# A change to a kernel

A Trainium2 kernel in raw Bass. Each change is traced through the code before it is run; then its result is given, and at the end why.

## The inputs

The reference program's inputs, by name, type and shape:

~~~text
L0_attn_x: float32 [4, 512, 128]
L0_attn_W_dq: float32 [64, 128]
L0_attn_W_uq: float32 [128, 64]
L0_attn_W_dkv: float32 [64, 128]
L0_attn_W_uk: float32 [128, 64]
L0_attn_W_uv: float32 [128, 64]
L0_attn_W_o: float32 [128, 128]
L0_ffn_router_w: float32 [128, 8]
L0_ffn_w0_kernel: float32 [8, 128, 688]
L0_ffn_w1_kernel: float32 [8, 128, 688]
L0_ffn_wo_kernel: float32 [8, 688, 128]
L1_attn_Wq: float32 [128, 128]
L1_attn_Wk: float32 [128, 128]
L1_attn_Wv: float32 [128, 128]
L1_attn_Wo: float32 [128, 128]
L1_attn_bo: float32 [128]
L1_ffn_Wr1: float32 [128, 32]
L1_ffn_br1: float32 [32]
L1_ffn_Wr2: float32 [32, 8]
L1_ffn_br2: float32 [8]
L1_ffn_Ws1: float32 [128, 512]
L1_ffn_bs1: float32 [512]
L1_ffn_Ws2: float32 [512, 128]
L1_ffn_bs2: float32 [128]
L1_ffn_We1: float32 [8, 128, 512]
L1_ffn_be1: float32 [8, 512]
L1_ffn_We2: float32 [8, 512, 128]
L1_ffn_be2: float32 [8, 128]
~~~

## The kernel

This version passes the check below. Parts that the changes do not touch are left out, as marked.

~~~python
from contextlib import ExitStack
import concourse.bass as bass
from concourse import mybir
F32 = mybir.dt.float32
F32R = mybir.dt.float32r
F16 = mybir.dt.float16
U32 = mybir.dt.uint32
I32 = mybir.dt.int32
BF16 = mybir.dt.bfloat16
ALU = mybir.AluOpType
ACT = mybir.ActivationFunctionType
AX = mybir.AxisListType.X
P = 128
BATCH, SEQ, C = 4, 512, 128
TOK = BATCH * SEQ
TILES = TOK // P
QT = SEQ // P
BLOCKS = TOK // 512
EPS = 1e-5
G, E = 8, 8
GTOK = TOK // G
CAP = (int(2.0 * GTOK / E) + 3) // 4 * 4
HID0 = 688
HCH = -(-HID0 // P)
HP = 8 * -(-HID0 // (8 * HCH))
HSZ = [min(HP, HID0 - HP * c) for c in range(HCH)]
SLOTS = E * CAP
# ... lines 28 to 31 left out
TURN = [2, 4]
# ... lines 33 to 35 left out
ICH = HID1 // P
E1 = E + 1
RH = C // 4
RING = 8
# ... lines 40 to 60 stand in the diff
KVL = 64
QUADS = NH // 4
UNITS = BATCH * QUADS
# ... lines 64 to 83 left out
CONST_AT = {}
# ... lines 85 to 131 left out
def program(nc, a, const, out):
    ctx = ExitStack()
    with ctx:
# ... lines 135 to 138 left out
        def over(name, under, skip, shape, dt):
            return nc.alloc_sbuf_tensor_at(name, shape, dt, offset=where[under] + skip)
# ... lines 141 to 145 left out
        def const_part(name, rows=P):
            lo, hi = CONST_AT[name]
            return K[0:rows, lo:hi]
        IDENT, IOTA = const_part("ident"), const_part("iota")
# ... lines 150 to 158 left out
        normed = sb("normed", [P, 2 * TOK])
# ... lines 160 to 171 left out
        lg, ex, raw, eq, key, m1, rest, m2, place = [te("r_" + n) for n in
# ... lines 173 to 180 left out
        at = [(2 * HID0 + HCH * C) * n for n in range(2)]
# ... lines 182 to 185 left out
        cmb = sb("cmb", [P, 4, SLOTS])
# ... lines 187 to 191 left out
        ei = sb("ei", [P, E, G, CAP])
        eo = sb("eo", [P, G, E, CAP])
# ... lines 194 to 210 left out
        ei_l = over("ei_low", "d1", 0, [P, E, G, CAP], F32R)
        u1h = over("u1_high", "aarena", 0, [P, E1, HID1], F32R)
        d1h = over("d1_high", "warena", 0, [P, E1, ICH, C], F32R)
        eo_f = eo[:, :, :, :].rearrange("p g e c -> p (g e c)")
        h1 = eo_f[0:RH + 1, 0:TOK]
# ... lines 216 to 218 left out
        hid_h = over("hid_high", "wide", 0, [P, RING, 512], F32R)
        hid_f = over("hid_full", "wide", 4 * RING * 512, [P, RING, 512], F32)
        hid_l = over("hid_low", "wide", 4 * RING * 512, [P, RING, 512], F32R)
        ei_f = ei[:, :, :, :].rearrange("p e g c -> p (e g c)")
        shared_t = cmb[:, :, :]
# ... lines 224 to 235 stand in the diff
        spare_dl = [over(f"spare_dl{n}", u, o + 6144, [P, ICH, C], F32R) for n, (u, o) in enumerate(spare_at)]
        m_b = sb("m_b", [P, TILES + 1, E], BF16)
        pos_f, a_f, b_f = [sb(n, [P, PAIRS1]) for n in ("pos_f", "a_f", "b_f")]
        pos_u, a_u, b_u = [sb(n, [P, PAIRS1], U32) for n in ("pos_u", "a_u", "b_u")]
        idx_u = sb("idx_u", [P, TABLE], U32)
        spares, spare_from, spare_to, spare_off = [sb(n, [P, E]) for n in ("spares", "spare_from", "spare_to", "spare_off")]
        pre = sb("pre", [P, E, E])
        spare_m, spare_m2 = [sb(n, [P, SPARE, E]) for n in ("spare_m", "spare_m2")]
        spare_w = sb("spare_w", [P, SPARE, ICH, E])
        spare_f = sb("spare_f", [P, SPARE])
        spare_e = sb("spare_e", [P, SPARE], I32)
        be1o = sb("be1o", [P, SPARE, ICH])
        be2o = sb("be2o", [P, SPARE])
        xn_d = nc.dram_tensor("xn_d", (TOK, C), F32).ap()
        y_d = nc.dram_tensor("y_d", ((STATIC + SPARE) * SLOTS1, C), F32).ap()
        awk, at = {}, 0
# ... lines 252 to 293 left out
        B = [pairs[n // 2][:, n % 2, :] for n in range(8)]
# ... lines 295 to 310 left out
        prep_ps, prep_sb = sem("prep_ps"), sem("prep_sb")
        ln = sems("ln", "var std xn xt_ps xt xl")
        split_h, split_l, d1_in = sem("split_h"), sem("split_l"), sem("d1_in")
# ... lines 314 to 320 stand in the diff
              sems("f1", F1), sems("at1", MX)]
        PH.append(dict(PH[3]))
        for half, s in enumerate(PH):
            s["half"] = half
            s["split"] = {3: 0, 5: 1}.get(half)
            s["pass"] = {0: 0, 2: 1}.get(half)
# ... lines 327 to 340 stand in the diff
            k4 = kvT_t[:, slot, 0, :, :].unsqueeze(1).to_broadcast([P, n, HD, NH])
            return prod[:, slot % 2, :].rearrange("p (q d k) -> p q d k", q=NH, d=HD)[:, q0:q1, :, :], q4, k4
        def expert_weights(n):
# ... lines 344 to 346 left out
            if which == "up":
# ... lines 348 to 356 left out
        def _(sp):
            sp.dma_start(IDENT, const[:, 0:P]).then_inc(ident_in, 16)
# ... lines 359 to 369 left out
            sp.dma_start(be1_rows[0:E * ICH, :], a[f1 + "be1"].rearrange("e (c p) -> (e c) p", p=P)).then_inc(aw_in, 16)
            sp.dma_start(be1_rows[E * ICH:E1 * ICH, :], a[f1 + "bs1"].rearrange("(c p) -> c p", p=P)).then_inc(aw_in, 16)
# ... lines 372 to 386 left out
            def experts(s):
# ... lines 388 to 390 left out
                with sp.Fori(0, E // 2 - 1) as i:
                    for n in range(2):
                        sp.wait_ge(s["up"], HCH * (2 * i + n + 1))
                        load_up(n, 2 * i + n + 2)
                        sp.wait_ge(s["down"], 2 * i + n + 1)
# ... lines 396 to 412 left out
            def mixture1(s):
# ... lines 414 to 417 left out
                def spare_weights(i):
                    r = i % SPARE_RING
                    e = sp.value_load(spare_e[0:1, i:i + 1], min_val=0, max_val=E - 1)
                    for dst, src in ((spare_uh, u1h), (spare_ul, u1l)):
                        sp.dma_start(dst[r][:, :].bitcast(F32), src[:, bass.ds(e, 1), :].rearrange("p e h -> p (e h)").bitcast(F32))\
                          .then_inc(s[f"sw{r}"], 16)
                    for dst, src in ((spare_dh, d1h), (spare_dl, d1l)):
                        sp.dma_start(dst[r][:, :, :].rearrange("p c o -> p (c o)").bitcast(F32),
                                     src[:, bass.ds(e, 1), :, :].rearrange("p e c o -> p (e c o)").bitcast(F32))\
                          .then_inc(s[f"sw{r}"], 16)
                def y_rows(v):
                    sp.wait_ge(s["taken"], n1(s, "taken", BLOCKS + v + 1))
                    rows = slice(SLOTS1 * TILE_ORDER[v], SLOTS1 * (TILE_ORDER[v] + 1))
                    sp.dma_start(y_d[rows, :].rearrange("(s p) c -> p s c", p=P), y_t[:, v % 2, :, :])\
                      .then_inc(s[f"y_out{v % 2}"], 16)
                sp.wait_ge(s["spare"], n1(s, "spare", 1))
                sp.wait_ge(s["xn_out"], n1(s, "xn_out", 16 * BLOCKS))
                sp.wait_ge(ln["xt_ps"], BLOCKS * (s["half"] + 1))
# ... lines 436 to 441 stand in the diff
                    done = spare_of(BLOCKS + v)
                    if done is not None and done + SPARE_RING < SPARE:
                        sp.wait_ge(s["down"], n1(s, "down", BLOCKS + v + 1))
                        spare_weights(done + SPARE_RING)
# ... lines 446 to 450 left out
            sp.wait_ge(PH[0]["down"], E)
            experts(PH[2])
            sp.wait_ge(PH[2]["up"], HCH * E)
# ... lines 454 to 465 left out
        def _(pool):
# ... lines 467 to 472 left out
            def token_low(s):
                for q in range(BLOCKS):
                    pool.wait_ge(mx0["xh"], BLOCKS * s["pass"] + q + 1)
# ... lines 476 to 479 left out
            def first_low(s):
                pool.wait_ge(mx0["gates"], s["pass"] + 1)
                pool.wait_ge(mx0["wh"], SPLITS0 * (E * s["pass"] + 1))
                pool.tensor_tensor(w_l[0][:, :, :], w_f[0], w_h[:, :, :].bitcast(F32), ALU.subtract).then_inc(mx0["wl"], SPLITS0)
            def low_parts(s):
                def pair(i, last=False):
                    for n in range(2):
                        e = E * s["pass"] + 2 * i + n
                        for k, (rows, c) in enumerate(((HP, slice(0, HCH - 1)), (HSZ[-1], slice(HCH - 1, HCH)))):
                            pool.wait_ge(mx0["oh"], 2 * e + k + 1)
                            pool.tensor_tensor(wo_l[n][0:rows, c, :], wo_s[n][0:rows, c, :], wo_h[0:rows, n, c, :].bitcast(F32),
                                               ALU.subtract).then_inc(mx0["ol"], 1)
                        if n == 0 and s["pass"] == 1:
                            pool.tensor_tensor(u1l[:, bass.ds(i, 1), :], u1[:, bass.ds(i, 1), :],
                                               u1h[:, bass.ds(i, 1), :].bitcast(F32), ALU.subtract).then_inc(split_l, 1)
                        if not (last and n == 1):
                            gate(4 * i + 2 * n + 2, 1 - n)
                            for k, hc in enumerate(SPLIT_AT.values()):
                                pool.wait_ge(mx0["wh"], SPLITS0 * (e + 1) + k + 1)
                                pool.tensor_tensor(w_l[1 - n][:, :, hc], w_f[1 - n][:, :, hc], w_h[:, :, hc].bitcast(F32),
                                                   ALU.subtract).then_inc(mx0["wl"], 1)
                def gate(t, half):
                    rows = wide_r[:, bass.ds(t, 2), :].bitcast(F32).rearrange("p t (e c) -> p t e c", e=E)
                    dst = cmb[:, 2 * half:2 * half + 2, :].rearrange("p t (e c) -> p t e c", e=E)
                    pool.tensor_tensor(dst, rows, rest[:, bass.ds(t, 2), :].unsqueeze(3).to_broadcast([P, 2, E, CAP]), ALU.mult)\
                        .then_inc(mx0["cmb"], 1)
# ... lines 506 to 559 left out
            def bias_row(s):
                pool.wait_ge(ln["xt"], BLOCKS * s["half"] + 1)
                pool.memset(h1[RH:RH + 1, :], 1.0).then_inc(s["ones_row"], 1)
            def split_weights():
                for n in range(EARLY, SPLITS):
                    full, hi, lo = expert_weights(n)
# ... lines 566 to 569 left out
                    pool.tensor_tensor(lo, full, hi.bitcast(F32), ALU.subtract).then_inc(split_l, 1)
                pool.wait_ge(split_l, SPLITS)
            def mixture1(s):
                bias_row(s)
                for k in range(POOL_UNITS * ICH):
                    pool.wait_ge(s["silu"], n1(s, "silu", k + 1))
                    pool.tensor_tensor(hid_l[:, k % RING, :], hid_f[:, k % RING, :],
                                       hid_h[:, k % RING, :].bitcast(F32), ALU.subtract).then_inc(s["rest_s"], 1)
# ... lines 578 to 590 stand in the diff
                    if g >= 4:
                        pool.wait_ge(s["got"], n1(s, "got", g - 3))
                    for n in range(4):
                        col = TILES * (n % 2) + 2 * g + n // 2
                        pool.indirect_dma_start(yk[:, g % 4, n, :], None, y_d[:, :],
                                                bass.IndirectOffsetOnAxis(ap=pos_u[:, col:col + 1], axis=0))\
# ... lines 597 to 609 left out
        def _(act):
# ... lines 611 to 616 left out
            def norm(s):
                for q in range(4):
                    act.wait_ge(ln["xt_ps"], BLOCKS * s["half"] + q + 1)
                    dst = XT if s["split"] is None else XTH
                    act.activation(dst[:, 512 * q:512 * q + 512], B[q % 2], ACT.Copy).then_inc(ln["xt"], 1)
            def high_weights(first, last):
                for n in range(first, last):
                    full, hi, _ = expert_weights(n)
                    if n == FIRST_DOWN:
                        act.wait_ge(d1_in, 16 * E1)
                    act.activation(hi, full, ACT.Copy).then_inc(split_h, 1)
            def take(k):
                dst, rows, cols = prepared[k]
                act.wait_ge(prep_ps, k + 1)
                src = B[k % 2][0:rows, 0:cols]
                if k in repeated:
                    src = src.rearrange("p (h d) -> p h d", h=NH).unsqueeze(2).to_broadcast([P, NH, 3, HD])
                act.activation(dst, src, ACT.Copy).then_inc(prep_sb, 1)
            def mixture0(s, first):
                norm(s)
                for q in range(BLOCKS):
                    act.wait_ge(ln["xn"], TILES * s["half"] + 4 * q + 4)
                    act.activation(XNH[:, 4 * q:4 * q + 4, :], XN[:, 4 * q:4 * q + 4, :], ACT.Copy).then_inc(mx0["xh"], 1)
# ... lines 640 to 648 left out
                act.activation(w_h[:, :, :], w_f[0], ACT.Copy).then_inc(mx0["wh"], SPLITS0)
# ... lines 650 to 657 left out
                act.sem_inc(s["eo"], 2)
                def outputs(i, n):
                    act.wait_ge(s["down"], 2 * i + n + 1)
                    act.activation(eo[:, :, bass.ds(2 * i + n, 1), :].rearrange("p g e c -> p g (e c)"),
                                   B[DOWN0[n]].rearrange("p (g c) -> p g c", g=G), ACT.Copy).then_inc(s["eo"], 1)
                def high(c, i, n, first, last):
                    if c < 2:
# ... lines 665 to 667 left out
                        act.activation(wo_h[0:rows, n, cc, :], wo_s[n][0:rows, cc, :], ACT.Copy).then_inc(mx0["oh"], 1)
                    elif c == 2 and not (first and n == 0):
                        outputs(i if n else i - 1, 1 - n)
                    elif c in SPLIT_AT and not (last and n == 1):
# ... lines 672 to 674 left out
                        act.activation(w_h[:, :, hc], w_f[1 - n][:, :, hc], ACT.Copy).then_inc(mx0["wh"], 1)
                def pair(i, first=False, last=False):
                    for n in range(2):
                        for c in range(HCH):
                            m = HSZ[c]
                            k = 2 * HCH * i + HCH * n + c
                            ring = (HCH * n + c) % RING0
                            act.wait_ge(s["up"], k + 1)
                            act.activation(hid0_f[0:m, ring, :], B[c % 2][0:m, :], ACT.Gelu_apprx_tanh).then_inc(s["gelu"], 1)
                            high(c, i, n, first, last)
                            act.wait_ge(s["hid"], k + 3)
                            act.activation(hid0_h[0:m, ring, :], hid0_f[0:m, ring, :], ACT.Copy).then_inc(mx0["hh"], 1)
# ... lines 687 to 700 left out
            def mixture1(s):
                norm(s)
                for q in range(BLOCKS):
                    act.wait_ge(s["h1_ps"], n1(s, "h1_ps", q + 1))
                    act.activation(h1[0:RH, 512 * q:512 * q + 512], B[4 + q % 2][0:RH, :], ACT.Relu,
                                   bias=br1c[:, 0:1]).then_inc(s["h1"], 1)
                act.wait_ge(s["shifted"], n1(s, "shifted", 1))
                act.activation(gates_p, lg[:, :, :], ACT.Exp).then_inc(s["ex"], 1)
                def bias(w, c):
                    i = spare_of(w)
                    return be1c[:, static_of(w), c:c + 1] if i is None else be1o[:, i, c:c + 1]
                def hidden(w, c):
                    k = ICH * w + c
                    ring = k % RING
# ... lines 715 to 732 stand in the diff
                    if w > 0:
                        shared(w - 1)
                    if w == 1:
                        act.wait_ge(s["dlt"], n1(s, "dlt", 1))
                        act.activation(e2t[:, :], e2t[:, :], ACT.Tanh, scale=0.25).then_inc(s["tanh"], 1)
                shared(BLOCKS - 1)
                inputs(BLOCKS)
# ... lines 740 to 747 stand in the diff
            def attention(s):
                norm(s)
                def hi(n, k):
# ... lines 751 to 753 left out
                    act.activation(qk_hi[:, k, :], B[projected(n)], ACT.Identity, bias=(K_ONE if k else 0.0)).then_inc(s["a_hi"], 1)
# ... lines 755 to 759 left out
                def step(u, j, base, do):
                    n = base
                    for x in range(8):
# ... lines 763 to 770 left out
                        if x == 1 and "o" in do:
                            act.wait_ge(s["pv"], u)
                            act.activation(osb, B[7], ACT.Copy).then_inc(s["os"], 1)
# ... lines 774 to 792 left out
                act.activation(osb, B[7], ACT.Copy).then_inc(s["os"], 1)
                norm_std(TILES - QT, TILES)
            def mixing(s):
# ... lines 796 to 808 left out
                def turned(b):
                    act.wait_ge(s["ot_ps"], b + 1)
                    act.activation(o_T[:, :], B[6], ACT.Copy).then_inc(s["ot"], 1)
# ... lines 812 to 840 left out
        def _(dve):
# ... lines 842 to 853 left out
            parts = 0
# ... lines 855 to 870 left out
            def norm(s):
                for q in range(BLOCKS):
                    dve.wait_ge(ln["xt"], BLOCKS * s["half"] + q + 1)
                    cols = slice(512 * q, 512 * q + 512)
                    dve.tensor_tensor(XTL[:, cols], B[q % 2], XTH[:, cols].bitcast(F32), ALU.subtract)\
                       .then_inc(ln["xl"], 1)
            def softmax(s, lps, ex, raw, ready=1):
                dve.wait_ge(s["logits"], ready)
                ch.step(dve.tensor_reduce(top[:, :], lps, AX, ALU.max))
                dve.tensor_tensor(lg[:, :, :], lps, bc(top[:, :]), ALU.subtract).then_inc(s["shifted"], 1)
# ... lines 881 to 894 left out
            def mixture0(s, first):
# ... lines 896 to 918 left out
                dve.tensor_tensor(place_p, place[:, :, :], key[:, :, :], ALU.add).then_inc(mx0["gates"], 1)
                dve.wait_ge(mx0["gates"], s["pass"] + 1)
                def gate_table():
                    ch.step(dve.tensor_tensor(m1[:, :, :], m1[:, :, :], bc(gate1[:, :]), ALU.mult))
                    ch.step(dve.tensor_tensor(m2[:, :, :], m2[:, :, :], bc(gate2[:, :]), ALU.mult))
                    dve.tensor_tensor(rest[:, :, :], m1[:, :, :], m2[:, :, :], ALU.add).then_inc(mx0["gt"], 1)
# ... lines 925 to 930 left out
                with dve.Fori(0, E // 2) as i:
                    for n in range(2):
                        for c in range(HCH):
                            m = HSZ[c]
                            k = 2 * HCH * i + HCH * n + c
                            ring = (HCH * n + c) % RING0
# ... lines 937 to 940 left out
                            dve.tensor_tensor(hid0_l[0:m, ring, :], hid0_f[0:m, ring, :], hid0_h[0:m, ring, :].bitcast(F32),
                                              ALU.subtract).then_inc(mx0["rest"], 1)
                            if c in TURN:
                                at = 4 * i + 2 * n + TURN.index(c)
                                dve.wait_ge(s["ct_ps"], at + 1)
                                dve.tensor_copy(wide[:, bass.ds(at, 1), :].rearrange("p t s -> p (t s)"), B[5 + TURN.index(c)])\
                                   .then_inc(s["ct"], 1)
                for q in range(BLOCKS):
                    add_half(s, q, B[OUT0[q]])
                    if q > 0:
                        norm_apply(4 * q - 4, 4 * q, parts)
                    norm_stats(4 * q, 4 * q + 4)
                norm_apply(TILES - 4, TILES, parts)
            def add_half(s, q, ps):
                dve.wait_ge(s["out"], q + 1)
                xq = X[:, 4 * q:4 * q + 4, :].rearrange("p t c -> p (t c)")
                ins = dve.scalar_tensor_tensor(xq, ps, 0.5, xq, ALU.mult, ALU.add)
# ... lines 958 to 960 left out
                const_part(n) for n in "cols token e_slots spare_slots e_id spare_id".split()]
            BELOW = const_part("below").rearrange("p (e f) -> p e f", f=E)
            def places1(s):
# ... lines 964 to 970 stand in the diff
                ch.step(dve.scalar_tensor_tensor(spare_off[:, :], spare_from[:, :], float(SLOTS1), SPARE_SLOTS, ALU.mult, ALU.add))
                ch.step(dve.scalar_tensor_tensor(place[:, :, :], ranks[:, 0:TILES, :], float(SLOTS1), bce(spare_off[:, :]),
                                                 ALU.is_ge, ALU.mult))
                ch.step(dve.tensor_tensor(slot, ranks[:, 0:TILES, :], place[:, :, :], ALU.add))
                ch.step(dve.tensor_tensor(slot, slot, bce(E_SLOTS), ALU.add))
                for m, at in ((m1, m1_p), (m2, m2_p)):
                    ins = dve.tensor_tensor(at, slot, m[:, :, :], ALU.mult)
                ch.step(ins)
                ch.step(dve.tensor_reduce(pos_f[:, :], m12_p, AX, ALU.add))
# ... lines 980 to 996 left out
                dve.tensor_copy(idx_u[:, :], table).then_inc(s["idx"], 1)
            def spares1(s):
# ... lines 999 to 1013 left out
                dve.tensor_reduce(be2o[:, :], spare_m[:, :, :], AX, ALU.add).then_inc(s["spare"], 1)
            def mixture1(s):
                norm(s)
                softmax(s, logits1, gates_p, gates_p, s["pass1"] + 1)
                first_max(gates_p, gate1, m1[:, :, :], key_p, key_p)
                ch.step(dve.scalar_tensor_tensor(gates_p, m1[:, :, :], -2.0, gates_p, ALU.mult, ALU.add))
                first_max(gates_p, gate2, m2[:, :, :], key_p, key_p)
                dve.tensor_tensor(m_b[:, 0:TILES, :], m1[:, :, :], m2[:, :, :], ALU.add).then_inc(s["m"], 1)
                dve.tensor_tensor(e2t[:, :], gate1[:, :], gate2[:, :], ALU.subtract).then_inc(s["dlt"], 1)
                places1(s)
                spares1(s)
                def low(w, c):
                    k = ICH * w + c
                    ring = k % RING
# ... lines 1028 to 1039 stand in the diff
                def expert_out(w):
                    dve.wait_ge(s["down"], n1(s, "down", w + 1))
                    if w - BLOCKS >= 2:
# ... lines 1043 to 1049 stand in the diff
                        xq = X[:, 4 * w:4 * w + 4, :].rearrange("p t c -> p (t c)")
                        dve.scalar_tensor_tensor(xq, B[5], 0.5, xq, ALU.mult, ALU.add).then_inc(s["taken"], 1)
                        return
# ... lines 1053 to 1088 stand in the diff
                more = s["half"] + 1 < len(PH)
                for q in range(BLOCKS):
                    for g in (2 * q, 2 * q + 1):
                        dve.wait_ge(s[f"yg{g % 4}"], n1(s, f"yg{g % 4}", 64 * (g // 4 + 1)))
                        for k, w in enumerate((w1t, w2t)):
                            for n in range(2):
                                t = 2 * g + n
                                ins = dve.scalar_tensor_tensor(X[:, t, :], yk[:, g % 4, 2 * n + k, :], w[:, t:t + 1], X[:, t, :],
                                                               ALU.mult, ALU.add)
                            if k == 0:
                                ch.step(ins)
                        ins.then_inc(s["got"], 1)
                    dve.wait_ge(s["got"], n1(s, "got", 2 * q + 2))
# ... lines 1102 to 1108 left out
            def attention(s):
# ... lines 1110 to 1115 left out
                def max_lo(n, u, j):
                    dve.wait_ge(s["nm_hi"], u + 1)
                    dve.scalar_tensor_tensor(nm[:, 1, :], B[6][0:4, :], -1.0, nm[:, 0, :].bitcast(F32),
                                             ALU.mult, ALU.subtract).then_inc(s["nm"], 1)
                    dve.wait_ge(s["nm"], u + 1)
                    dve.sem_inc(s["a_free"], 1)
                def maxima(u, j, g):
                    r, blocks = MAXIMA[g]
                    dve.wait_ge(s["mx_ps"], NMAX * u + g + 1)
                    at = 0
# ... lines 1126 to 1137 left out
                def heads_add(n, u, b, j):
# ... lines 1139 to 1142 left out
                    dve.tensor_tensor(xs, xs, o4, ALU.add).then_inc(s["heads"], 1)
# ... lines 1144 to 1263 left out
        def _(pe):
# ... lines 1265 to 1298 left out
            def parts(out, wh, wl, xh, xl, start=True, stop=True):
                pe.matmul(out, wh, xh, start=start, stop=False)
                pe.matmul(out, wh, xl, start=False, stop=False)
                return pe.matmul(out, wl, xh, start=False, stop=stop)
            def mixture0(s, first):
# ... lines 1304 to 1343 left out
                def down(i, n, c):
                    if c == 0:
                        pe.wait_ge(s["eo"], 2 * i + n + 1)
                    if c in (0, HCH - 1):
                        pe.wait_ge(mx0["ol"], 2 * (E * s["pass"] + 2 * i + n) + 1 + (c > 0))
                    pe.wait_ge(mx0["rest"], HCH * (E * s["pass"] + 2 * i + n) + c + 1)
                    m = HSZ[c]
                    ring = (HCH * n + c) % RING0
                    ins = parts(B[DOWN0[n]], wo_h[0:m, n, c, :], wo_l[n][0:m, c, :], hid0_h[0:m, ring, :], hid0_l[0:m, ring, :],
                                start=(c == 0), stop=(c == HCH - 1))
                    if c == HCH - 1:
                        ins.then_inc(s["down"], 1)
                def pair(i, first=False):
                    for n in range(2):
                        xin = [v[:, bass.ds(2 * i + n, 1), :, :].rearrange("p e g c -> p (e g c)") for v in (ei_h, ei_l)]
                        for c in range(HCH):
# ... lines 1360 to 1362 left out
                            if c % 2 == 0:
                                pe.wait_ge(mx0["wl"], SPLITS0 * (E * s["pass"] + 2 * i + n) + c // 2 + 1)
                            for k in range(2):
                                ins = parts(B[2 * k + c % 2][0:m, :], w_h[:, k, hc], w_l[n][:, k, hc], *xin)
                            ins.then_inc(s["up"], 1)
# ... lines 1368 to 1371 left out
                            if c in TURN:
                                k = TURN.index(c)
                                pe.wait_ge(mx0["cmb"], G * s["pass"] + 2 * i + n + 1)
# ... lines 1375 to 1383 left out
                pe.wait_ge(s["eo"], E + 2)
# ... lines 1385 to 1405 left out
            def mixture1(s):
                norm(s)
                pe.wait_ge(split_l, EARLY + 1)
                for q in range(BLOCKS):
                    pe.wait_ge(ln["xt"], BLOCKS * s["half"] + q + 1)
                    pe.wait_ge(ln["xl"], BLOCKS * s["split"] + q + 1)
# ... lines 1412 to 1414 left out
                    parts(B[4 + q % 2][0:RH, :], wr1_h[:, :], wr1_l[:, :], XTH[:, cols], XTL[:, cols]).then_inc(s["h1_ps"], 1)
# ... lines 1416 to 1419 left out
                ins.then_inc(s["logits"], 1)
                def inputs(w, c):
                    if w < BLOCKS:
                        cols = slice(512 * w, 512 * w + 512)
                        return XTH[:, cols], XTL[:, cols]
# ... lines 1425 to 1431 stand in the diff
                        pe.wait_ge(s["silu"], n1(s, "silu", k - ICH + 1))
                    x2 = inputs(w, c)
                    h = slice(P * c, P * c + P)
                    i = spare_of(w)
                    if i is None:
                        e = static_of(w)
                        wh, wl = u1h[:, e, h], u1l[:, e, h]
                    else:
                        r = i % SPARE_RING
# ... lines 1441 to 1447 stand in the diff
                    if c == 0 and w >= 2:
                        if w - 2 < BLOCKS:
                            pe.wait_ge(s["sh"], n1(s, "sh", w - 1))
                        else:
                            pe.wait_ge(s["ys"], n1(s, "ys", w - 1 - BLOCKS))
                    if w < POOL_UNITS:
                        pe.wait_ge(s["rest_s"], n1(s, "rest_s", k + 1))
                    else:
                        pe.wait_ge(s["rest"], n1(s, "rest", k - ICH * POOL_UNITS + 1))
                    if spare_of(w) is None:
                        e = static_of(w)
                        wh, wl = d1h[:, e, c, :], d1l[:, e, c, :]
# ... lines 1460 to 1466 stand in the diff
                    if w < BLOCKS:
                        pe.wait_ge(s["sh"], n1(s, "sh", w + 1))
                        src = shared_t[:, w, :]
                    else:
                        pe.wait_ge(s["ys"], n1(s, "ys", w - BLOCKS + 1))
# ... lines 1472 to 1489 stand in the diff
                    up(0, c)
                for c in range(ICH):
                    up(1, c)
                    down(0, c)
# ... lines 1494 to 1500 left out
                for w in range(1, BLOCKS):
                    for c in range(ICH):
                        if w + 1 < BLOCKS:
                            up(w + 1, c)
                        down(w, c)
# ... lines 1506 to 1511 left out
                for w in range(BLOCKS):
                    turn(w)
                pe.wait_ge(split_l, SPLITS)
# ... lines 1515 to 1530 stand in the diff
                for _ in range(n):
                    pe.matmul(B[7], ident_b[:, :], ident_b[:, :].unsqueeze(1).to_broadcast([P, 4, P]), start=True, stop=True)
            def attention(s):
                norm(s)
                pe.wait_ge(prep_sb, len(gives))
                pe.wait_ge(ln["xt"], BLOCKS * (s["half"] + 1))
                def project(n, b, j, k):
# ... lines 1538 to 1540 left out
                    pe.matmul(B[projected(n)], w, XT[:, bass.ds(SEQ * b, SEQ)], start=True, stop=True).then_inc(s["a_full"], 1)
# ... lines 1542 to 1553 left out
                def rows_mask(u, g):
# ... lines 1555 to 1557 left out
                    at = P * blocks[0]
# ... lines 1559 to 1561 left out
                def rows_scores(j, g):
# ... lines 1563 to 1565 left out
                    at = 0
# ... lines 1567 to 1721 left out
~~~

## The check

Each version is built for the chip and then run in the instruction-level simulator with its race detector on. The run must end, and the outputs must be finite and agree with the reference within bounds. A version can fail by a data race, a semaphore race, a deadlock, NaN or inf, wrong values, a read of memory that it has not written, or a refusal by the build. The simulator fills memory that was never written with NaN and refuses most reads of bytes that still belong to an earlier tile. The race detector takes semaphore waits and drains, with what follows from them, as order. Queue order serves between TensorE's matmuls and transposes, except in the row-tile case below; on another engine it does not order a compute instruction's write after an earlier compute instruction's read, whatever the distance. It also counts as data races, when nothing orders them, two engines on one PSUM bank and 32-partition quadrant, reads included; two matmuls from different row tiles of one tiling mode into one bank and quadrant; and two Pool instructions in which different Q7 cores both read or both write the same 16 partitions, the cores being counted from each operand's start partition. A wait on an engine's compute instruction covers its earlier compute instructions. Most reads of SBUF or PSUM bytes last written under another tensor's name are refused, padding included.

## Change 1, to the kernel above

~~~diff
--- before.py
+++ after.py
@@ -40,21 +40,25 @@
 POOL_HEADS = 4
 TOP = 2
 STATIC = E
-SPARE = E - 1
-SLOTS1 = 512
+SLOTS1 = 256
+SPARE = TOP * TOK // SLOTS1 - 1
+ROWS1 = SLOTS1 // P
+X_RING = 4
 TABLE = (STATIC + SPARE) * SLOTS1 // P
 UNITS1 = BLOCKS + STATIC + SPARE
-TILE_ORDER = [n // 2 + STATIC * (n % 2) for n in range(STATIC + SPARE)]
+TILE_ORDER = [0, 1] + [v for n in range(6) for v in (STATIC + 2 * n, STATIC + 2 * n + 1, 2 + n)] + list(range(STATIC + 12, STATIC + SPARE))
 FIRST_SPARE = BLOCKS + TILE_ORDER.index(STATIC)
 def spare_of(w):
     v = TILE_ORDER[w - BLOCKS] if w >= BLOCKS else 0
     return v - STATIC if v >= STATIC else None
 def static_of(w):
     return E if w < BLOCKS else TILE_ORDER[w - BLOCKS]
+def width(w):
+    return 512 if w < BLOCKS else SLOTS1
 PAIRS1 = TOP * TILES
 POOL_UNITS = BLOCKS
 OH_CHUNK = 8
-SPARE_RING = 3
+SPARE_RING = 4
 GROUPS1 = 8
 NH = 16
 HD = C // NH
@@ -224,12 +228,12 @@
         yk = over("y_rows", "cmb", 0, [P, 4, 4, C], F32)
         oh_b = over("slot_in", "ei", 0, [P, PAIRS1, P], F16)
         oh_a = over("slot_block", "ei", 8192, [P, PAIRS1, TABLE], F16)
-        y_t = over("y_turned", "ei", 0, [P, 2, 4, C], F32)
-        x_t = over("x_rows", "ei", 12288, [P, 3, 4, C], F32)
-        xh = over("x_high", "ei", 18432, [P, 2, 512], F32R)
-        xl = over("x_low", "ei", 22528, [P, 2, 512], F32R)
-        y_s = over("y_cols", "ei", 26624, [P, 2, 512], F32)
-        spare_at = [("normed", 0), ("normed", 4 * TOK), ("cmb", 0)]
+        y_t = over("y_turned", "ei", 0, [P, 2, ROWS1, C], F32)
+        x_t = over("x_rows", "ei", 12288, [P, X_RING, ROWS1, C], F32)
+        xh = over("x_high", "ei", 18432, [P, 3, SLOTS1], F32R)
+        xl = over("x_low", "ei", 21504, [P, 3, SLOTS1], F32R)
+        y_s = over("y_cols", "ei", 4096, [P, 2, SLOTS1], F32)
+        spare_at = [("normed", 0), ("normed", 4 * TOK), ("cmb", 0), ("eo", 8192)]
         spare_uh = [over(f"spare_uh{n}", u, o, [P, HID1], F32R) for n, (u, o) in enumerate(spare_at)]
         spare_ul = [over(f"spare_ul{n}", u, o + 2048, [P, HID1], F32R) for n, (u, o) in enumerate(spare_at)]
         spare_dh = [over(f"spare_dh{n}", u, o + 4096, [P, ICH, C], F32R) for n, (u, o) in enumerate(spare_at)]
@@ -314,7 +318,7 @@
         mx0 = sems("mx0", "xh xlo w_in0 w_in1 wo_in0 wo_in1 wh wl oh ol m1 p1 m1c p2 gates gt cmb ei el hh rest")
         F0 = ("logits shifted ex disp disp_ps up gelu hid down eo eot_ps eot ct_ps ct out x")
         F1 = ("xn_out ones_row h1_ps h1 logits shifted ex m ranked oh table idx spare dlt tanh up silu hi rest_s rest down "
-              "sh xg0 xg1 xg2 xt xh xl ys turned taken y_out0 y_out1 sw0 sw1 sw2 yg0 yg1 yg2 yg3 got x")
+              "sh xg0 xg1 xg2 xg3 xt xh xl ys turned taken y_out0 y_out1 sw0 sw1 sw2 sw3 yg0 yg1 yg2 yg3 got x")
         AT = ("v_ps v va a_full a_hi a_free mx_ps mx nm_hi nm nm_dma st exp pv os heads")
         MX = "qkv_ps qkv prod made sc_ps sub ex pv_free pv o o_out rows ot_ps ot out_ps x"
         PH = [sems("f0a", F0), sems("at0", AT), sems("f0b", F0),
@@ -327,14 +331,20 @@
             s["pass1"] = {3: 0, 5: 1}.get(half)
         PER1 = dict(xn_out=64, ones_row=1, h1_ps=4, h1=4, logits=1, shifted=1, ex=1, m=1, ranked=1, oh=PAIRS1 // OH_CHUNK, table=1, idx=1,
                     spare=1, dlt=1, tanh=1, up=ICH * UNITS1, silu=ICH * UNITS1, hi=UNITS1 - POOL_UNITS, rest_s=ICH * POOL_UNITS,
-                    rest=ICH * (UNITS1 - POOL_UNITS), down=UNITS1, sh=BLOCKS, xg0=320, xg1=320, xg2=320, xt=15, xh=15, xl=15,
-                    ys=15, turned=UNITS1, taken=UNITS1, y_out0=128, y_out1=112, sw0=192, sw1=128, sw2=128,
+                    rest=ICH * (UNITS1 - POOL_UNITS), down=UNITS1, sh=BLOCKS, xt=STATIC + SPARE, xh=STATIC + SPARE, xl=STATIC + SPARE,
+                    ys=STATIC + SPARE, turned=UNITS1, taken=UNITS1,
+                    y_out0=16 * -(-(STATIC + SPARE) // 2), y_out1=16 * ((STATIC + SPARE) // 2),
                     yg0=128, yg1=128, yg2=128, yg3=128, got=GROUPS1, x=BLOCKS)
+        for r in range(X_RING):
+            PER1[f"xg{r}"] = 16 * ROWS1 * len(range(r, STATIC + SPARE, X_RING))
+        for r in range(SPARE_RING):
+            PER1[f"sw{r}"] = 64 * len(range(r, SPARE, SPARE_RING))
         def n1(s, name, n):
             return n + s["pass1"] * PER1[name]
         def projected(n):
             return 2 + n if isinstance(n, int) and n < 6 else 6
         block = ctx.enter_context(nc.Block())
+        x_turned = B[4][:, 0:SLOTS1]
         def head_products(queries, slot, q0, q1):
             n = q1 - q0
             q4 = queries.rearrange("p (q d) -> p q d", q=n).unsqueeze(3).to_broadcast([P, n, HD, NH])
@@ -436,6 +446,8 @@
                 spare_weights(0)
                 sp.wait_ge(s["up"], n1(s, "up", ICH * BLOCKS))
                 spare_weights(1)
+                sp.wait_ge(s["logits"], s["pass1"] + 1)
+                spare_weights(3)
                 sp.wait_ge(s["turned"], n1(s, "turned", BLOCKS))
                 spare_weights(2)
                 for v in range(STATIC + SPARE):
@@ -578,13 +590,13 @@
                 pool.wait_ge(s["idx"], n1(s, "idx", 1))
                 pool.wait_ge(s["xn_out"], n1(s, "xn_out", 16 * BLOCKS))
                 for v in range(STATIC + SPARE):
-                    if v >= 3:
-                        pool.wait_ge(s["xt"], n1(s, "xt", v - 2))
-                    for k in range(4):
-                        pool.indirect_dma_start(x_t[:, v % 3, k, :], None, xn_d[:, :],
-                                                bass.IndirectOffsetOnAxis(ap=idx_u[:, 4 * TILE_ORDER[v] + k:4 * TILE_ORDER[v] + k + 1],
-                                                                          axis=0))\
-                            .then_inc(s[f"xg{v % 3}"], 16)
+                    if v >= X_RING:
+                        pool.wait_ge(s["xt"], n1(s, "xt", v - X_RING + 1))
+                    for k in range(ROWS1):
+                        at = ROWS1 * TILE_ORDER[v] + k
+                        pool.indirect_dma_start(x_t[:, v % X_RING, k, :], None, xn_d[:, :],
+                                                bass.IndirectOffsetOnAxis(ap=idx_u[:, at:at + 1], axis=0))\
+                            .then_inc(s[f"xg{v % X_RING}"], 16)
                 pool.wait_ge(s["y_out0"], n1(s, "y_out0", 16 * -(-(STATIC + SPARE) // 2)))
                 pool.wait_ge(s["y_out1"], n1(s, "y_out1", 16 * ((STATIC + SPARE) // 2)))
                 for g in range(GROUPS1):
@@ -715,18 +727,19 @@
                     act.wait_ge(s["up"], n1(s, "up", k + 1))
                     if w == FIRST_SPARE and c == 0:
                         act.wait_ge(s["spare"], n1(s, "spare", 1))
-                    ins = act.activation(hid_f[:, ring, :], B[c], ACT.Silu, bias=bias(w, c))
+                    n = width(w)
+                    ins = act.activation(hid_f[:, ring, 0:n], B[c][:, 0:n], ACT.Silu, bias=bias(w, c))
                     if w < POOL_UNITS or c + 1 < ICH:
-                        ins = act.activation(hid_h[:, ring, :], B[c], ACT.Silu, bias=bias(w, c))
+                        ins = act.activation(hid_h[:, ring, 0:n], B[c][:, 0:n], ACT.Silu, bias=bias(w, c))
                     ins.then_inc(s["silu"], 1)
                 def shared(i):
                     act.wait_ge(s["down"], n1(s, "down", i + 1))
                     act.activation(shared_t[:, i, :], B[6 + i % 2], ACT.Identity, bias=be2c[:, E:E1]).then_inc(s["sh"], 1)
                 def inputs(w):
                     act.wait_ge(s["xt"], n1(s, "xt", w - BLOCKS + 1))
-                    if w - BLOCKS >= 2:
-                        act.wait_ge(s["up"], n1(s, "up", ICH * (w - 1)))
-                    act.activation(xh[:, w % 2, :], B[4], ACT.Copy).then_inc(s["xh"], 1)
+                    if w - BLOCKS >= 3:
+                        act.wait_ge(s["up"], n1(s, "up", ICH * (w - 2)))
+                    act.activation(xh[:, w % 3, :], x_turned, ACT.Copy).then_inc(s["xh"], 1)
                 for w in range(BLOCKS):
                     for c in range(ICH):
                         hidden(w, c)
@@ -740,8 +753,10 @@
                 for w in range(BLOCKS, UNITS1):
                     for c in range(ICH):
                         hidden(w, c)
-                        if c == 1 and w + 1 < UNITS1:
-                            inputs(w + 1)
+                        if w == BLOCKS and c == 1:
+                            inputs(BLOCKS + 1)
+                        if c == (3 if w == BLOCKS else 1) and w + 2 < UNITS1:
+                            inputs(w + 2)
                 if s["half"] + 1 < len(PH):
                     for q in range(BLOCKS):
                         norm_std(4 * q, 4 * q + 4)
@@ -964,7 +979,7 @@
                 dve.wait_ge(s["ranked"], n1(s, "ranked", 1))
                 count = ranks[:, TILES, :]
                 ch.step(dve.tensor_scalar(spares[:, :], count, float(SLOTS1), None, ALU.is_gt))
-                for k in (2, 3):
+                for k in range(2, TOK // SLOTS1):
                     ch.step(dve.scalar_tensor_tensor(spares[:, :], count, float(k * SLOTS1), spares[:, :], ALU.is_gt, ALU.add))
                 ch.step(dve.tensor_tensor(pre[:, :, :], BELOW, spares[:, :].unsqueeze(1).to_broadcast([P, E, E]), ALU.mult))
                 ch.step(dve.tensor_reduce(spare_from[:, :], pre[:, :, :], AX, ALU.add))
@@ -1028,12 +1043,14 @@
                     dve.wait_ge(s["silu"], n1(s, "silu", k + 1))
                     if c == ICH - 1:
                         dve.wait_ge(s["hi"], n1(s, "hi", w - POOL_UNITS + 1))
-                    dve.tensor_tensor(hid_l[:, ring, :], hid_f[:, ring, :], hid_h[:, ring, :].bitcast(F32),
+                    n = width(w)
+                    dve.tensor_tensor(hid_l[:, ring, 0:n], hid_f[:, ring, 0:n], hid_h[:, ring, 0:n].bitcast(F32),
                                       ALU.subtract).then_inc(s["rest"], 1)
                 def high(w):
                     k = ICH * w + ICH - 1
                     dve.wait_ge(s["silu"], n1(s, "silu", k + 1))
-                    dve.tensor_copy(hid_h[:, k % RING, :], hid_f[:, k % RING, :]).then_inc(s["hi"], 1)
+                    n = width(w)
+                    dve.tensor_copy(hid_h[:, k % RING, 0:n], hid_f[:, k % RING, 0:n]).then_inc(s["hi"], 1)
                 def bias(w):
                     i = spare_of(w)
                     return be2c[:, static_of(w):static_of(w) + 1] if i is None else be2o[:, i:i + 1]
@@ -1043,7 +1060,7 @@
                         dve.wait_ge(s["turned"], n1(s, "turned", w - 1))
                     if w == FIRST_SPARE:
                         dve.wait_ge(s["spare"], n1(s, "spare", 1))
-                    dve.tensor_scalar(y_s[:, w % 2, :], B[6 + w % 2], bias(w), None, ALU.add).then_inc(s["ys"], 1)
+                    dve.tensor_scalar(y_s[:, w % 2, :], B[6 + w % 2][:, 0:SLOTS1], bias(w), None, ALU.add).then_inc(s["ys"], 1)
                 def take(w):
                     dve.wait_ge(s["turned"], n1(s, "turned", w + 1))
                     if w < BLOCKS:
@@ -1053,36 +1070,32 @@
                     v = w - BLOCKS
                     if v >= 2:
                         dve.wait_ge(s[f"y_out{v % 2}"], n1(s, f"y_out{v % 2}", 16 * (v // 2)))
-                    dve.tensor_copy(y_t[:, v % 2, :, :].rearrange("p s c -> p (s c)"), B[5]).then_inc(s["taken"], 1)
+                    dve.tensor_copy(y_t[:, v % 2, :, :].rearrange("p s c -> p (s c)"), B[5][:, 0:SLOTS1]).then_inc(s["taken"], 1)
                 def inputs(w):
                     dve.wait_ge(s["xh"], n1(s, "xh", w - BLOCKS + 1))
-                    dve.tensor_tensor(xl[:, w % 2, :], B[4], xh[:, w % 2, :].bitcast(F32), ALU.subtract).then_inc(s["xl"], 1)
-                def lows(w, after):
+                    dve.tensor_tensor(xl[:, w % 3, :], x_turned, xh[:, w % 3, :].bitcast(F32), ALU.subtract).then_inc(s["xl"], 1)
+                def lows(w, between):
                     for c in range(ICH):
                         if c == ICH - 1:
                             high(w)
                         low(w, c)
-                        if c == 1:
-                            after()
+                        if c == 1 and between < UNITS1:
+                            inputs(between)
                 dve.wait_ge(s["tanh"], n1(s, "tanh", 1))
                 dve.tensor_scalar(w1t[:, :], e2t[:, :], 0.25, 0.25, ALU.mult, ALU.add)
                 ch.step(dve.tensor_scalar(w2t[:, :], e2t[:, :], -0.25, 0.25, ALU.mult, ALU.add))
                 for w in range(BLOCKS):
                     take(w)
                 inputs(BLOCKS)
-                lows(BLOCKS, lambda: inputs(BLOCKS + 1))
+                lows(BLOCKS, BLOCKS + 1)
+                inputs(BLOCKS + 2)
                 for w in range(BLOCKS, UNITS1):
                     if w > BLOCKS:
                         expert_out(w - 1)
-                    def between():
-                        if w > BLOCKS:
-                            take(w - 1)
-                        if w + 2 < UNITS1:
-                            inputs(w + 2)
                     if w + 1 < UNITS1:
-                        lows(w + 1, between)
-                    else:
-                        between()
+                        lows(w + 1, w + 3)
+                    if w > BLOCKS:
+                        take(w - 1)
                 expert_out(UNITS1 - 1)
                 take(UNITS1 - 1)
                 dve.wait_ge(s["taken"], n1(s, "taken", UNITS1))
@@ -1425,7 +1438,7 @@
                     if c == 0:
                         pe.wait_ge(s["xh"], n1(s, "xh", w - BLOCKS + 1))
                         pe.wait_ge(s["xl"], n1(s, "xl", w - BLOCKS + 1))
-                    return xh[:, w % 2, :], xl[:, w % 2, :]
+                    return xh[:, w % 3, :], xl[:, w % 3, :]
                 def up(w, c):
                     k = ICH * w + c
                     if w > 0:
@@ -1441,7 +1454,7 @@
                         if c == 0:
                             pe.wait_ge(s[f"sw{r}"], n1(s, f"sw{r}", 64 * (i // SPARE_RING + 1)))
                         wh, wl = spare_uh[r][:, h], spare_ul[r][:, h]
-                    parts(B[c], wh, wl, *x2).then_inc(s["up"], 1)
+                    parts(B[c][:, 0:width(w)], wh, wl, *x2).then_inc(s["up"], 1)
                 def down(w, c):
                     k = ICH * w + c
                     ring = k % RING
@@ -1460,7 +1473,9 @@
                     else:
                         r = spare_of(w) % SPARE_RING
                         wh, wl = spare_dh[r][:, c, :], spare_dl[r][:, c, :]
-                    ins = parts(B[6 + w % 2], wh, wl, hid_h[:, ring, :], hid_l[:, ring, :], start=(c == 0), stop=(c == ICH - 1))
+                    n = width(w)
+                    ins = parts(B[6 + w % 2][:, 0:n], wh, wl, hid_h[:, ring, 0:n], hid_l[:, ring, 0:n],
+                                start=(c == 0), stop=(c == ICH - 1))
                     if c == ICH - 1:
                         ins.then_inc(s["down"], 1)
                 def turn(w):
@@ -1472,18 +1487,19 @@
                         src = y_s[:, w % 2, :]
                     if w > 0:
                         pe.wait_ge(s["taken"], n1(s, "taken", w))
-                    for k in range(4):
+                    for k in range(width(w) // P):
                         ins = pe.transpose(B[5][:, P * k:P * k + P], src[:, P * k:P * k + P], IDENT)
                     ins.then_inc(s["turned"], 1)
                 def turn_in(w):
                     v = w - BLOCKS
-                    pe.wait_ge(s[f"xg{v % 3}"], n1(s, f"xg{v % 3}", 64 * (v // 3 + 1)))
+                    r = v % X_RING
+                    pe.wait_ge(s[f"xg{r}"], n1(s, f"xg{r}", 16 * ROWS1 * (v // X_RING + 1)))
                     if v == 0:
                         pe.wait_ge(s["idx"], n1(s, "idx", 1))
                     else:
                         pe.wait_ge(s["xl"], n1(s, "xl", v))
-                    for k in range(4):
-                        ins = pe.transpose(B[4][:, P * k:P * k + P], x_t[:, v % 3, k, :], IDENT)
+                    for k in range(ROWS1):
+                        ins = pe.transpose(x_turned[:, P * k:P * k + P], x_t[:, r, k, :], IDENT)
                     ins.then_inc(s["xt"], 1)
                 pe.wait_ge(split_l, FIRST_DOWN + 1)
                 for c in range(ICH):
@@ -1515,16 +1531,16 @@
                 turn_in(BLOCKS)
                 for c in range(ICH):
                     up(BLOCKS, c)
-                    if c == 1:
-                        turn_in(BLOCKS + 1)
+                    if c % 2:
+                        turn_in(BLOCKS + 1 + c // 2)
                 for w in range(BLOCKS, UNITS1):
                     for c in range(ICH):
                         if w + 1 < UNITS1:
                             up(w + 1, c)
                         down(w, c)
-                        if c == 1 and w + 2 < UNITS1:
-                            turn_in(w + 2)
-                        if c == 1 and w > BLOCKS:
+                        if c == 1 and w + 3 < UNITS1:
+                            turn_in(w + 3)
+                        if c == 3 and w > BLOCKS:
                             turn(w - 1)
                 turn(UNITS1 - 1)
             def busy(n):
~~~

### Trace

1. Hunks in order.
- Constants: `SLOTS1` 256, `SPARE` 15, `ROWS1` 2, `X_RING` 4, `SPARE_RING` 4, a new `TILE_ORDER`, and `width(w)`.
- Overlays: `y_t`, `x_t`, `xh`, `xl`, `y_s` resized, `xl` and `y_s` also moved; fourth spare slot at `("eo", 8192)`.
- Semaphores: `xg3`, `sw3`; `PER1` recomputed; `x_turned` is the first 256 columns of B[4].
- SP: `spare_weights(3)` behind `logits`.
- Pool: two gathers per tile, ring of 4.
- ACT: widths, `xh` ring of 3, `inputs` one unit earlier.
- DVE: `spares` up to k=7, widths, `xl` ring of 3, `take` after `lows`.
- PE: widths, `turn_in(w + 3)`, `turn(w - 1)` at c==3.

2. Are the tiles covered and sufficient? `SPARE` = 4096/256 - 1 = 15, so there are 23 tiles, `TABLE` = 46 and `UNITS1` = 27. `TILE_ORDER` is 0,1, then (8,9,2), (10,11,3) ... (18,19,7), then 20,21,22: 2+18+3 = 23, each once. `FIRST_SPARE` = 6. An expert needs floor((n-1)/256) spares; eight loaded experts sum to at most (4096-8)/256, thus 15, and two experts of 2048 need 14. `spares` counts k=1 by the first step and k=2..7 by `range(2, TOK // SLOTS1)`, reaching 7 for 2048. The slot constants and `spare_id` are built in unseen lines. The largest `idx_u` column is 2*22+1 = 45, inside 46.

3. Do the overlays collide? `CAP` = 64, so `ei` and `eo` are 16384 B each, and the old offsets already run from one into the other. In bytes from `ei`:
- `y_t` 0..2048
- `y_s` 4096..6144
- `oh_b` 0..8192
- `oh_a` 8192..11136
- `x_t` 12288..16384
- `xh` 18432..21504
- `xl` 21504..24576
- spare slot 3: 24576..32768

Slot 3 holds four 2048-byte parts and ends exactly at the end of `eo`. `h1` is 16384..24576, so it touches `xh` and `xl` but not slot 3.

4. `y_s` now lies on `oh_b`. Can DVE write it while PE reads the one-hots? The first write is `expert_out(4)`, behind `down` of unit 4. That needs the input turned by `turn_in(4)`, which waits `idx`, and `idx` comes after the table built from the one-hots. PE's `down` also covers its earlier reads. In pass two the last `y_s` readers are covered through `turned` and `taken`.

5. `xh` over `h1`: ACT waits `xt`, a PE instruction after the router matmuls, and DVE waits `xh` before `xl`. The router reads have ended.

6. Slot 3's first load waits `up` ≥ 16 and then `logits`; both are PE increments later than the `h1` reads. Who else holds upper `eo` during mixture1 stands partly in omitted lines. Among printed names, `xl` and `y_s` have left that area. All of `spare_uh[3]`, `spare_ul[3]`, `spare_dh[3]`, `spare_dl[3]` is written by the DMAs under those names before PE reads.

7. Semaphore totals. `sw0..sw3` receive 4, 4, 4, 3 fills, hence 256, 256, 256, 192. PE waits 64*(i//4+1), the full four DMAs. `xg0..3` receive 6, 6, 6, 5 fills of 32: 192, 192, 192, 160. PE waits 32*(v//4+1). A refill of `xg` r waits `xt` ≥ v-3, the turn of tile v-4, so PE has consumed the previous full count. No wait relies on a partial DMA count, which the Trainium skill's DMA page warns about. `y_out0` is 12*16 and `y_out1` 11*16, matching 23 rows.

8. Rings of three. Inputs for w=7: slot 1, last used by unit 4. ACT waits `up` ≥ 4*5 = 20, which is unit 4 complete. DVE writes `xl` slot 1 after `xh` ≥ 4, so it inherits that order. For w=26: slot 2, last used by 23, `up` ≥ 96 = 4*24. Units 4, 5, 6 take slots 1, 2, 0 unused.

9. First trips, looking for a cycle. PE: `turn_in(4)`, up(4,0), up(4,1), `turn_in(5)`, up(4,2), up(4,3), `turn_in(6)`. `turn_in(5)` needs `xl` 1, DVE `inputs(4)`; `turn_in(6)` needs `xl` 2, DVE's `inputs(5)` after low(4,1). ACT runs inputs(4), hidden(4,0..1), inputs(5), hidden(4,2..3), inputs(6), and DVE follows the same order. PE w=4: up(5,0), down(4,0), up(5,1), down(4,1), `turn_in(7)` with `xl` ≥ 3 from DVE's inputs(6), which waits on nothing later. ACT's inputs(7) follows hidden(5,1), whose `up` precedes `turn_in(7)`. This closes.

10. Middle trip w=10. DVE: expert_out(9), lows(11) with inputs(13), take(9). PE: up(11,*) interleaved with down(10,*), `turn_in(13)` at c=1, `turn(9)` at c=3. down(10,0) needs `ys` of unit 8, already given in DVE trip 9. `turn(9)` needs `ys` of 9 and `taken` ≥ 9, which is take(8) at the end of DVE trip 9. DVE's take(9) needs `turned` 10, and PE reaches it after down(10,3), whose lows ended in DVE trip 9. expert_out(10) waits `turned` ≥ 9, already true.

11. Last trips: DVE inputs end at w+3=26 (w=23), ACT's at w+2=26 (w=24), PE's at w=23. PE turns 25 in trip 26 and then 26; DVE takes 25, then expert_out(26), take(26). The `taken` total is 27.

12. Can SP lock with the later `take`? take(9) is v=5 and waits `y_out1` ≥ 32, row 3. SP's placement of `y_rows` is in omitted lines. With a lag of zero to two tiles, row 3's turn needs at most `down` of unit 9, complete before take(9). In the other direction, `y_rows(v)` needs take of unit 4+v, hence ups of unit 6+v. Those use at most two spares beyond the current one, and the ring preloads four. Any such lag is free of a cycle.

13. Spare refills wait `down` of the slot's old unit; down follows the unit's up on PE, so it covers the last reads of all four parts. Slot 2 (`cmb`) is rewritten by `yk` only after all `y_out`, which follow every down.

14. PSUM. B[4]: ACT reads, DVE reads after `xh`, PE rewrites after `xl` ≥ v. B[5]: `taken` ≥ w guards PE. B[6+w%2]: `sh` (w-2 < `BLOCKS`) or `ys` of w-2 guards. B[c]: `silu` of the earlier unit guards. Narrow matmuls are 256 fp32 columns in one bank; reads use the same 256 columns. GpSimd touches no PSUM in the new lines.

15. Ring of 8 in `hid_f/h/l`: up(w) follows down(w-2) on PE, and that down waited for the lows. Narrow writes, reads and subtractions all use `width(w)`, so no stale columns are read.

16. Space grows by roughly 2 KiB (`spare_w` +1024, `spare_m` and `spare_m2` +512, small rest); the total cannot be formed here. SP's `value_load` count rises from 7 to 15 per pass; its register handling is not shown. Two more semaphores are taken, `xg3` and `sw3`.

17. Weighing: no printed line leaves an access unordered, a count wrong or a cycle. The riskiest new access is the fourth spare slot's load into upper `eo`, closed by the `up` and `logits` waits and by `xl` ending at 24576. What remains is unseen constants, space and registers. The forecast is a pass.

Verdict before the run: it passes the check (chance of passing: 80 in 100).

### Result

The version passed the check. It also gave the right result on a Trainium2 chip.

## Why change 1 passed

A near version failed with a data race:

~~~text
PsumBankConflict: PSUM bank conflict (core 0): Activation READ(banks2) and the earlier PE WRITE(banks2) both use PSUM bank 4, partitions 0-31, and nothing orders them: the earlier instruction is PE instruction #3253 and engine Activation is only synchronized with PE instructions through #3245.
Prior Instruction I-10465 :  PE Matmult out=[dt.float32@banks2_set+128:[[1024, 128], [1, 128]]] in=[dt.float32@consts_set:[[834, 128], [1, 128]], dt.float32@x_rows_75_set+640:[[1024, 128], [1, 128]]] start_tensor_calc=True stop_tensor_calc=True is_transpose=True tile_size=(128, 128) tile_position=(0, 0)  update:S[f1_xt]++1
[cut]
~~~

From that version to this one:

~~~diff
--- before.py
+++ after.py
@@ -345,7 +345,5 @@
             return 2 + n if isinstance(n, int) and n < 6 else 6
         block = ctx.enter_context(nc.Block())
-        def x_turned(w):
-            at = SLOTS1 * (w % 2)
-            return B[4][:, at:at + SLOTS1]
+        x_turned = B[4][:, 0:SLOTS1]
         def head_products(queries, slot, q0, q1):
             n = q1 - q0
@@ -742,5 +740,5 @@
                     if w - BLOCKS >= 3:
                         act.wait_ge(s["up"], n1(s, "up", ICH * (w - 2)))
-                    act.activation(xh[:, w % 3, :], x_turned(w), ACT.Copy).then_inc(s["xh"], 1)
+                    act.activation(xh[:, w % 3, :], x_turned, ACT.Copy).then_inc(s["xh"], 1)
                 for w in range(BLOCKS):
                     for c in range(ICH):
@@ -1076,5 +1074,5 @@
                 def inputs(w):
                     dve.wait_ge(s["xh"], n1(s, "xh", w - BLOCKS + 1))
-                    dve.tensor_tensor(xl[:, w % 3, :], x_turned(w), xh[:, w % 3, :].bitcast(F32), ALU.subtract).then_inc(s["xl"], 1)
+                    dve.tensor_tensor(xl[:, w % 3, :], x_turned, xh[:, w % 3, :].bitcast(F32), ALU.subtract).then_inc(s["xl"], 1)
                 def lows(w, between):
                     for c in range(ICH):
@@ -1499,8 +1497,8 @@
                     if v == 0:
                         pe.wait_ge(s["idx"], n1(s, "idx", 1))
-                    elif v >= 2:
-                        pe.wait_ge(s["xl"], n1(s, "xl", v - 1))
+                    else:
+                        pe.wait_ge(s["xl"], n1(s, "xl", v))
                     for k in range(ROWS1):
-                        ins = pe.transpose(x_turned(w)[:, P * k:P * k + P], x_t[:, r, k, :], IDENT)
+                        ins = pe.transpose(x_turned[:, P * k:P * k + P], x_t[:, r, k, :], IDENT)
                     ins.then_inc(s["xt"], 1)
                 pe.wait_ge(split_l, FIRST_DOWN + 1)
~~~

The easiest place to break is B[4], where PE turns inputs, ACT copies them to `xh`, and DVE subtracts them into `xl`. In `turn_in`, every tile after the first waits `pe.wait_ge(s["xl"], n1(s, "xl", v))`, so DVE has finished tile v-1. DVE itself waited for `xh`, so ACT's read is over too.

The near version alternated two 256-column halves and waited only for `xl` ≥ v-1 from v = 2, with no such wait at v = 1. That protects the half being rewritten, but not the bank. ACT could still be reading tile v-1 in the other half.

The message shows exactly a PE transpose at `banks2_set+128`, updating `f1_xt`, against an Activation read synchronized only through #3245, while the write is #3253. Source offset `x_rows_75_set+640` is ring slot 2, k = 1, so it is the closing transpose of an even unit. The read is likely the `xh` copy of the preceding unit; the message does not name that instruction.

The deciding rule is in the message, the check and the Trainium skill's PSUM page: two engines collide on one bank and quadrant even at disjoint columns. The skill calls it a real hardware error; the near version on a chip is not run.

The stricter wait makes no cycle: PE needs `xl` 3 for `turn_in(7)`, and DVE gives it in `inputs(BLOCKS + 2)` before entering the loop.

The trace in hindsight. The forecast was right. Step 14 decided it: "PE rewrites after `xl` ≥ v" is what the near version lacked, and step 9 showed that this wait closes without a cycle. Recounted: 23 tiles, 27 units, `sw` totals 256, 256, 256, 192, `xg` totals 192, 192, 192, 160, and slot 3 at bytes 24576 to 32768. Steps 2, 6, 12 and 16 rested partly on left-out lines: the spare constants, other holders of upper `eo`, the placement of `y_rows`, and space and registers. The pass settles these for the checked run, and the chip result was right as well.

To carry over. When a change narrows tiles so that two fit in one PSUM bank, check that the producer's wait covers every other engine's read of the whole bank and quadrant, not just of the columns it rewrites.
